# A change to a kernel

A Trainium2 kernel in Tile. Each change is traced through the code before it is run; then its result is given, and at the end why.

## The inputs

From the reference program:

~~~python
kernel_name = 'mk_gnn_preln_d1_gnn_r8_1a4c0d'
_drawn_inputs = setup_inputs
def setup_inputs(seed: int=0):
    np.random.seed(seed)
    _w = jnp.asarray
    def _rec_inputs():
        import jax
        import jax.numpy as jnp
        _gk = jax.random.key(seed)
        x = -0.0005121 + 1.001 * jax.random.normal(jax.random.fold_in(_gk, 1), (6250, 64), jnp.float32)
        _s = jax.random.randint(jax.random.fold_in(_gk, 2), (100000,), 0, 6250, jnp.int32)
        _d = jax.random.randint(jax.random.fold_in(_gk, 3), (100000,), 0, 6250, jnp.int32)
        _loop = jnp.arange(6250, dtype=jnp.int32)
        src = jnp.concatenate([_s, _d, _loop])
        dst = jnp.concatenate([_d, _s, _loop])
        _o = jnp.argsort(dst, stable=True)
        src = src[_o]
        dst = dst[_o]
        edge_attr_64 = -8.16379e-05 + 0.999858 * jax.random.normal(jax.random.fold_in(_gk, 12), (206250, 64), jnp.float32)
        return (x, src, dst, edge_attr_64)
    x, src, dst, edge_attr_64 = _rec_inputs()
    def _L0_gnn_setup():
        import jax, jax.numpy as jnp
        import numpy as np
        N_NODES = 6250
        N_EDGES = 200000
        HID = 64
        key = jax.random.key(seed)
        ks = jax.random.split(key, 8)
        node_feat = jax.random.normal(ks[0], (N_NODES, HID), dtype=jnp.float32)
        edge_feat = jax.random.normal(ks[1], (N_EDGES, HID), dtype=jnp.float32)
        src = jax.random.randint(ks[2], (N_EDGES,), 0, N_NODES, dtype=jnp.int32)
        dst = jax.random.randint(ks[3], (N_EDGES,), 0, N_NODES, dtype=jnp.int32)
        s1 = 1.0 / np.sqrt(HID)
        s2 = 1.0 / np.sqrt(2 * HID)
        W1 = jax.random.uniform(ks[4], (HID, 2 * HID), jnp.float32, -s1, s1)
        b1 = jax.random.uniform(ks[5], (2 * HID,), jnp.float32, -s1, s1)
        W2 = jax.random.uniform(ks[6], (2 * HID, HID), jnp.float32, -s2, s2)
        b2 = jax.random.uniform(ks[7], (HID,), jnp.float32, -s2, s2)
        return {'node_feat': node_feat, 'edge_feat': edge_feat, 'src': src, 'dst': dst, 'W1': W1, 'b1': b1, 'W2': W2, 'b2': b2}
    _L0_gnn_all = _L0_gnn_setup()
    _L0_gnn_in = {k: v for k, v in _L0_gnn_all.items() if k in ('W1', 'b1', 'W2', 'b2')}
    del _L0_gnn_all
    return {'x': x, 'src': src, 'dst': dst, 'edge_attr_64': edge_attr_64, 'L0_gnn_W1': _L0_gnn_in['W1'], 'L0_gnn_b1': _L0_gnn_in['b1'], 'L0_gnn_W2': _L0_gnn_in['W2'], 'L0_gnn_b2': _L0_gnn_in['b2']}
def setup_inputs(seed=0):
    import zlib
    import numpy as np
    out = dict(_drawn_inputs(seed))
    spreads = {}
    factors = {'L0_gnn_b1': 7.07, 'L0_gnn_b2': 3.761}
    for name, (base, spread) in spreads.items():
        noise = np.random.default_rng([zlib.crc32(name.encode()), seed]).standard_normal(out[name].shape)
        drawn = base * np.exp(spread * noise) if base else spread * noise
        out[name] = jnp.asarray(drawn.astype(out[name].dtype))
    for name, factor in factors.items():
        out[name] = (out[name] * factor).astype(out[name].dtype)
    return out
~~~

## The kernel

This version passes the check below. Parts that the changes do not touch are left out, as marked.

~~~python
from contextlib import ExitStack
import concourse.bass as bass
import concourse.tile as tile
from concourse import mybir
from concourse.bass import ds
from concourse.masks import make_identity
from concourse._compat import with_exitstack
F32 = mybir.dt.float32
BF16 = mybir.dt.bfloat16
I32 = mybir.dt.int32
I16 = mybir.dt.int16
AF = mybir.ActivationFunctionType
OP = mybir.AluOpType
AX = mybir.AxisListType
PSUM = bass.MemoryType.PSUM
P = 128
N = 6250
E = 206250
D = 64
# ... lines 20 to 22 left out
J = 8
G = -(-E // (P * J))
GN = 256
GB = 2
W = 42
CN = 42
JQ = 4
JP = 3
CT = JQ * JP
CE = CT * P
CQ = JP * P
QS = (0, 8, 19, 21)
WQ = 21
QP = 32
assert WQ <= QP and JQ * QP == 128 and QS[-1] + WQ == CN
# ... lines 38 to 44 stand in the diff
LO_BITS = 7
# ... lines 46 to 60 stand in the diff
FAR = 16383
ST = 6
STEPS = BT // ST
# ... lines 64 to 70 stand in the diff
NR = GN * P * J // L1 // P
# ... lines 72 to 87 stand in the diff
    dram = ctx.enter_context(tc.tile_pool(name="dram", bufs=1, space=bass.MemoryType.DRAM))
    ps = ctx.enter_context(tc.tile_pool(name="ps", bufs=2, space=PSUM))
    work = ctx.enter_context(tc.tile_pool(name="work", bufs=2))
    small = ctx.enter_context(tc.tile_pool(name="small", bufs=1))
    table = dram.tile([HI * P, D], F32, name="table")
    packed = dram.tile([QA * 2 * P * J, 1], I32, name="packed")
# ... lines 94 to 100 stand in the diff
    order = tc.manual_schedule()
    order.__enter__()
    firsts_i = small.tile([P, NR], I32, name="firsts_i")
    nc.sync.dma_start(firsts_i.unsqueeze(2), dst_g.rearrange("q h (r k) -> q (h r) k", k=L1)[:, :, 0:1])
    src = pr.tile([P, GA * J], I32, name="src")
    nc.scalar.dma_start(src, src_t[:, :GA * J])
    dstn = pr.tile([P, 2, P * J], I32, name="dstn")
    nc.sync.dma_start(dstn, dst_g)
    firstp_i = small.tile([1, GP], I32, name="firstp_i")
    nc.scalar.dma_start(firstp_i.rearrange("o (q h k) -> o q h k", h=2, k=1),
                        dst_g[GA // 2:G // 2, :, 0:1].unsqueeze(0))
    xl = consts.tile([P, HI + 1, D], F32, tag="x", name="xl")
    nc.sync.dma_start(xl[:, :HI - 1, :], x[:N - N % P, :].rearrange("(h l) d -> l h d", l=P))
    nc.gpsimd.memset(xl[:, HI - 1, :], 0.0)
    nc.sync.dma_start(xl[:N % P, HI - 1, :], x[N - N % P:, :])
# ... lines 116 to 119 left out
    starts = small.tile([1, NT * RC], F32, name="starts")
    nc.vector.memset(starts, 0.0)
    ones = consts.tile([P, P], F32, name="ones")
# ... lines 123 to 132 left out
    nc.gpsimd.iota(iota_hw, pattern=[[HW, IC + 1]], base=0, channel_multiplier=0,
                   allow_small_or_imprecise_dtypes=True)
    iota_v = pr.tile([P, P], F32, name="iota_v")
    nc.gpsimd.iota(iota_v, pattern=[[V, P]], base=-HW, channel_multiplier=0,
                   allow_small_or_imprecise_dtypes=True)
    nfirst = small.tile([P, IC], F32, name="nfirst")
    nc.gpsimd.iota(nfirst, pattern=[[HW, IC]], base=0, channel_multiplier=V,
                   allow_small_or_imprecise_dtypes=True)
    ident = consts.tile([P, P], F32, name="ident")
    make_identity(nc, ident)
    iota = consts.tile([P, WR], F32, name="iota")
    nc.gpsimd.iota(iota, pattern=[[1, WR]], base=0, channel_multiplier=0,
                   allow_small_or_imprecise_dtypes=True)
    iota_lo = consts.tile([P, P], BF16, name="iota_lo")
    nc.gpsimd.iota(iota_lo, pattern=[[1, P]], base=0, channel_multiplier=0,
                   allow_small_or_imprecise_dtypes=True)
# ... lines 149 to 153 left out
    for k, of in enumerate((1.0 - W, 0.5, WQ - 0.5, SPAN - 0.5)):
        nc.gpsimd.memset(edge_w[:, k:k + 1], of)
    needed = small.tile([1, GP], F32, name="needed")
    nc.gpsimd.iota(needed, pattern=[[31, GP]], base=NEED_P, channel_multiplier=0,
                   allow_small_or_imprecise_dtypes=True)
    begins_i = pr.tile([P, NC], I32, name="begins_i")
    nc.gpsimd.iota(begins_i, pattern=[[CV, NC]], base=P, channel_multiplier=-1)
    row_e = small.tile([1, JQ], F32, name="row_e")
    nc.gpsimd.iota(row_e, pattern=[[CQ, JQ]], base=0, channel_multiplier=0, allow_small_or_imprecise_dtypes=True)
# ... lines 163 to 167 left out
    nc.gpsimd.iota(iota_q, pattern=[[CN, CQ]], base=CN - 1, channel_multiplier=0)
    select = consts.tile([P, W], F32, name="select")
    nc.gpsimd.memset(select, 1.0)
    for q in range(JQ):
        part = select[q * QP:(q + 1) * QP, :]
        nc.gpsimd.affine_select(part, part, pattern=[[1, W]], compare_op=OP.is_equal, fill=0.0, base=-QS[q],
                                channel_multiplier=-1)
        nc.gpsimd.affine_select(part, part, pattern=[[0, W]], compare_op=OP.is_ge, fill=0.0, base=WQ - 1,
                                channel_multiplier=-1)
# ... lines 177 to 195 left out
    pf = ps.tile([P, IC], F32, tag="po", name="pf", bufs=1)
# ... lines 197 to 207 left out
    def gather(rows, source, index, op=OP.bypass):
# ... lines 209 to 216 left out
    def seek(i0, n):
        for i in range(i0, i0 + n):
            inrow = small.tile([P, L1], BF16, name="inrow", bufs=2)
            nc.scalar.activation(inrow, rows_of[i], AF.Sign, bias=nhalf[:, i:i + 1], accum_out=first[:, i, 1:2])
    def place(i0, n):
        to = first[:, i0:i0 + n, 0]
        nc.vector.scalar_tensor_tensor(to, first[:, i0:i0 + n, 1], -0.5, middle[:, i0:i0 + n],
                                       op0=OP.mult, op1=OP.add)
        nc.vector.tensor_scalar(first_i[:, i0:i0 + n], to, float(EA), None, op0=OP.min)
    rel = consts.tile([P, NT * RC, JQ, JP], BF16, name="rel")
    dst_p = consts.tile([P, GP, J], I32, name="dst_p")
    rel_p = dst_p.bitcast(F32)
# ... lines 229 to 235 left out
    def chunk_starts(c0, c1, tag="po", bufs=1):
        px = ps.tile([P, GN], F32, tag=tag, name="pstart", bufs=bufs)
        for i in range(IC):
            a, z = max(-(-i * P // CV), c0), min(-(-(i + 1) * P // CV), c1)
            if a < z:
                nc.tensor.matmul(px[:1, a - c0:z - c0], first[:, i, 0:1], begins[:, a:z], start=True, stop=True)
        known["s", c0] = px
    def chunk_rows(c0, c1):
        px = known.pop(("s", c0))
        s = starts[:, c0:c1]
        nc.vector.tensor_scalar(s, px[:1, :c1 - c0], float(G * P * J - CE), None, op0=OP.min)
        nc.vector.tensor_copy(starts_i[:, c0:c1], s)
    def chunk_columns(t0, t1, tag="po", bufs=1):
        px = ps.tile([P, NT + 1], F32, tag=tag, name="pcols", bufs=bufs)
        n = (t1 - t0) * RC
        assert n <= JP * RC
        quarters = late.tile([P, JP * RC, JQ], F32, tag="dstq", bufs=2, name="quarters")[0:1, :n]
        nc.vector.tensor_tensor(quarters, starts[:, t0 * RC:t1 * RC].unsqueeze(2).to_broadcast([1, n, JQ]),
                                row_e.unsqueeze(1).to_broadcast([1, n, JQ]), op=OP.add)
        rows = [(t, quarters[:, (t - t0) * RC:(t - t0 + 1) * RC, :]) for t in range(t0, t1)]
        if t0 == 0:
            rows.append((NT, row_n))
        for t, of in rows:
            nc.tensor.matmul(px[:, t:t + 1], of.rearrange("o c q -> o (c q)"), ones[0:1, 0:1], start=True, stop=True)
        known["t", t0] = px
    def chunk_index(t0, t1):
        px = known.pop(("t", t0))
        nc.vector.tensor_copy(cols_i[:, t0:t1], px[:, t0:t1])
        nc.vector.tensor_scalar(cols[:, t0:t1], px[:, t0:t1], -float(CN), float(CN * EA), op0=OP.mult, op1=OP.add)
        if t0 == 0:
            nc.vector.tensor_copy(cols[:, NT:], px[:, NT:])
    pvs = {}
    dsts = {}
    def fetch_dst(t):
        dsts[t] = late.tile([P, CQ], I32, tag="dstq", bufs=2, name="dstq")
        gather(dsts[t], dst_g.rearrange("q h (k o) -> (q h k) o", o=1), cols_i[:, t:t + 1])
    def chunk_nodes(t):
        dst = dsts.pop(t)
        relq = dst.bitcast(F32)
        nc.vector.tensor_scalar(relq, dst, cols[:, NT:], float(CN * RC * t), op0=OP.subtract, op1=OP.subtract)
        nc.vector.scalar_tensor_tensor(relq, iota_q, cols[:, t:t + 1], relq, op0=OP.subtract, op1=OP.max)
        known["n", t] = relq
    def chunk_turn(t):
        relq = known.pop(("n", t)).rearrange("r (p k) -> r k p", k=JP)
        pt = ps.tile([P, JP, P], F32, tag="po", name="pdst", bufs=1)
        for k in range(JP):
            nc.tensor.transpose(pt[:, k, :], relq[:, k, :], ident)
        nc.scalar.activation(rel[:, t * RC:(t + 1) * RC].rearrange("p c q k -> p (c q) k"),
                             pt.rearrange("p k r -> p r k"), AF.Copy)
    feats = {}
    bases = {}
    bank = ps.tile([P, GB * D], F32, name="bank", bufs=1)
    nc.vector.memset(bank, 0.0)
    units = []
    for b in range(NW):
        c0, c1 = (start[b] // CN, min(start[b + 1], NS) // CN)
        units += [(b, c, min(c1 - c, GB)) for c in range(c0, c1, GB)]
    assert sum(n for _, _, n in units) == NC
    def load(u):
        if u >= len(units):
            return
        _, c, n = units[u]
        at = nc.values_load_multi_w_load_instructions(
            starts_i[0:1, c:c + n], engines=[mybir.EngineType.SP], min_val=0, max_val=G * P * J - CE,
            skip_runtime_bounds_check_because="sums of edges before, at most that by a min")[1]
        feats[u] = [work.tile([P, CT, D], F32, name="feat", bufs=4) for _ in range(n)]
        for k in range(n):
            nc.sync.dma_start(feats[u][k].rearrange("p (q k) d -> p q (k d)", q=JQ),
                              edge[ds(at[k], CE), :].rearrange("(q p k) d -> p q (k d)", p=P, k=JP))
    hot_of = {}
# ... lines 306 to 312 stand in the diff
                                iota[:, :WQ].unsqueeze(1).to_broadcast([P, n * CT, WQ]), op=OP.is_equal)
    def chunk_sum(u):
        n = units[u][2]
        hot, feat = hot_of.pop(u), feats.pop(u)
        for i in range(n):
            for k in range(JP):
                for q in range(JQ):
                    j = q * JP + k
                    nc.tensor.matmul(bank[q * QP:q * QP + WQ, i * D:(i + 1) * D], hot[:, i, j, :], feat[i][:, j, :],
                                     start=(k == 0), stop=(k == JP - 1))
        by_node[u] = work.tile([P, GB, D], F32, name="by_node")
        nc.scalar.activation(by_node[u][:, :n].rearrange("p c d -> p (c d)"), bank[:, :n * D], AF.Copy)
        load(u + 2)
    def chunk_place(u):
        b, c, n = units[u]
        o = (NX * V if b == SB else 0) - start[b]
        of = by_node.pop(u)
        for i in range(n):
            a = (c + i) * CN + o
            nc.tensor.matmul(pvs[b][0][i * D:(i + 1) * D, a:a + CN], of[:, i, :], select, start=False, stop=False)
    to_add = []
    done_at = [0] * G
    def add_sums():
        for g, pa in to_add:
            for b in range(GB):
                done_at[g + b] = max(made)
                to = agg[:, ds(bases.pop(g + b), W)]
                nc.vector.tensor_tensor(to, to, pa[:, b, :], op=OP.add)
# ... lines 341 to 356 stand in the diff
        got = nc.values_load_multi_w_load_instructions(
            base_i[0:1, g:g + n], engines=[mybir.EngineType.DVE], min_val=0, max_val=N - 1,
            skip_runtime_bounds_check_because="clamped to 0 .. N - 1 where base_i is written")[1]
        bases.update({g + i: got[i] for i in range(n)})
    xh = xl[:, :HI, :]
    stat = late.tile([P, 4, HI], F32, name="stat")
    mean, var, rs, t = (stat[:, k, :] for k in range(4))
    thirds = [(0, 16), (16, 32), (32, HI)]
    squares = {}
    def wide(a, h0, h1):
        return a[:, h0:h1].unsqueeze(2).to_broadcast([P, h1 - h0, D])
    def norm_mean():
        nc.vector.tensor_reduce(mean, xh, AX.X, OP.add)
        nc.vector.tensor_scalar(mean, mean, 1.0 / D, None, op0=OP.mult)
# ... lines 371 to 382 stand in the diff
    def norm_scale():
        nc.vector.reciprocal(rs, t)
        nc.vector.tensor_tensor(t, rs, rs, op=OP.mult)
        nc.vector.tensor_tensor(t, t, var, op=OP.mult)
        nc.vector.tensor_scalar(t, t, -0.5, 1.5, op0=OP.mult, op1=OP.add)
        nc.vector.tensor_tensor(rs, rs, t, op=OP.mult)
# ... lines 389 to 395 stand in the diff
        nc.vector.tensor_tensor(xh[:, h0:h1], xh[:, h0:h1], h3[:, h0:h1, :D], op=OP.subtract)
        nc.scalar.activation(h3[:, h0:h1, D:2 * D], xh[:, h0:h1], AF.Copy)
    def norm_c(k):
        h0, h1 = thirds[k]
        nc.vector.tensor_tensor(h3[:, h0:h1, 2 * D:], xh[:, h0:h1], h3[:, h0:h1, D:2 * D], op=OP.subtract)
    for i in range(6):
        fetch_row(i)
    srcf = src.bitcast(F32)
    nc.scalar.activation(srcf, src, AF.Copy)
    srcv = srcf.rearrange("p (q h j) -> p q h j", h=2, j=J)
    for h in range(2):
        pt = ps.tile([P, J, P], F32, tag="pc", name="psrc")
        for j in range(J):
            nc.tensor.transpose(pt[:GA // 2, j, :], srcv[:, :, h, j], ident)
        nc.scalar.activation(srcl[:GA // 2, h].rearrange("q p j -> q j p"), pt[:GA // 2], AF.Copy)
    firstp = small.tile([1, GP], F32, name="firstp")
    nc.vector.tensor_copy(firstp, firstp_i)
    pe = ps.tile([P, GP], F32, tag="po", name="pe", bufs=1)
    nc.tensor.matmul(pe, ones[0:1, :], firstp, start=True, stop=True)
    nc.scalar.activation(row2[:, GA:], pe, AF.Copy)
    nc.vector.tensor_scalar(begins_i, begins_i, P - 1, None, op0=OP.bitwise_and)
    nc.vector.tensor_scalar(begins, begins_i, 0, None, op0=OP.is_equal)
# ... lines 418 to 422 left out
    seek(0, 6)
    norm_mean()
    place(0, 3)
    for i in range(6, 11):
        fetch_row(i)
    for k in range(3):
        norm_center(k)
        seek(6 + k, 1)
    place(3, 3)
    for k in range(3):
# ... lines 433 to 439 stand in the diff
    nc.sync.dma_start(w1s[:D, :], w1)
    nc.sync.dma_start(w1s[D:, :], w1)
    w2s = consts.tile([HID, D], F32, name="w2s")
    nc.sync.dma_start(w2s, w2)
    b1s = consts.tile([HID, 1], F32, name="b1s")
    nc.sync.dma_start(b1s, b1.rearrange("(p o) -> p o", o=1))
    b2s = consts.tile([NP, D], F32, name="b2s")
    nc.sync.dma_start(b2s, b2.partition_broadcast(NP))
# ... lines 448 to 453 stand in the diff
    behind = small.tile([P, IC], F32, name="behind")
    words_of = {}
    def fetch_words(i0, n, p, index):
        words_of[i0] = late.tile([P, 2, SLOTS + 1], I32, name="words", bufs=2)
        for i in range(n):
            gather(words_of[i0][:p, i, :], packed[:, :], index[i])
    def fetch_pair(i0):
        n = min(2, IC - i0)
        fetch_words(i0, n, P, [first_i[:, i:i + 1] for i in range(i0, i0 + n)])
    unpacked = {}
    def unpack(i0, n, p, base):
        words = words_of.pop(i0)
        klo = late.tile([P, 2, SLOTS], I32, name="klo")
        khi = late.tile([P, 2, SLOTS + 1], I32, name="khi")
        nc.vector.tensor_scalar(klo[:p, :n], words[:p, :n, :SLOTS], P - 1, None, op0=OP.bitwise_and)
        nc.vector.tensor_scalar(khi[:p, :n], words[:p, :n], LO_BITS, None, op0=OP.logical_shift_right)
        klof = klo.bitcast(F32)
        nc.scalar.activation(klof[:p, :n], klo[:p, :n], AF.Copy)
        khif = late.tile([P, 2, SLOTS + 1], F32, name="khif")
        nc.vector.tensor_tensor(khif[:p, :n], khi[:p, :n], base.unsqueeze(2).to_broadcast([p, n, SLOTS + 1]),
                                op=OP.subtract)
        unpacked[i0] = klof, khif
    def turn(i0, n, p, cols):
        klof, khif = unpacked.pop(i0)
        pk = ps.tile([P, 2, 2, P], F32, tag="po", name="pk", bufs=1)
        for i in range(n):
            nc.tensor.transpose(pk[:, 0, i, :p], klof[:p, i, :], ident[:p, :p])
            nc.tensor.transpose(pk[:, 1, i, :p], khif[:p, i, :SLOTS], ident[:p, :p])
        pk = pk.rearrange("s k i p -> s k (i p)")
        for a, z, col in cols:
            nc.scalar.activation(keys[:, :, col:col + z - a, :],
                                 pk[:, :, a:z].unsqueeze(3).to_broadcast([P, 2, z - a, 2]), AF.Copy)
        if i0 < IC:
            nc.scalar.activation(behind[:, i0:i0 + n], khif[:, :n, SLOTS], AF.Copy)
    def unpack_pair(i0):
        n = min(2, IC - i0)
        unpack(i0, n, P, nbase[:, i0:i0 + n])
    def turn_pair(i0):
        n = min(2, IC - i0)
        end = min(n * P, NWIN - i0 * P)
        mid = min(max(SB * BT - i0 * P, 0), end)
        turn(i0, n, P, [(a, z, i0 * P + a + o) for a, z, o in ((0, mid, 0), (mid, end, NX)) if a < z])
    second_n = consts.tile([1, NX], I32, name="second_n")
    second_b = small.tile([NX, 1], F32, name="second_b")
    def second_flags():
        fl = small.tile([P, 3, IC], F32, name="fl")
        rank, tmp, one = (fl[:, k, :] for k in range(3))
        flag = small.tile([P, IC], BF16, name="flag")
        nc.vector.tensor_scalar(tmp, behind, 0.0, None, op0=OP.is_ge)
        nc.vector.scalar_tensor_tensor(flag, behind, float(SPAN), tmp, op0=OP.is_lt, op1=OP.mult)
        nc.vector.tensor_scalar(first[:, :, 2], first[:, :, 0], float(SLOTS), float(EA), op0=OP.add, op1=OP.min)
        nc.vector.tensor_scalar(first[:, :, 1], nbase, float(SPAN), None, op0=OP.add)
        nc.vector.tensor_scalar(one, nfirst, float(DUMP), None, op0=OP.subtract)
        prk = ps.tile([P, IC], F32, tag="po", name="prk", bufs=1)
        nc.tensor.matmul(prk, below, flag, start=True, stop=False)
        for i in range(IC - 1):
            nc.tensor.matmul(prk[:, i + 1:], onesb, flag[:, i:i + 1].to_broadcast([P, IC - 1 - i]),
                             start=False, stop=(i == IC - 2))
# ... lines 512 to 518 stand in the diff
        px, pn = pxn[:, :2], pxn[:, 2:]
        for i in range(IC):
            nc.tensor.matmul(px[:NX, :], pick[:, i, :], first[:, i, 1:3], start=(i == 0), stop=(i == IC - 1))
        for i in range(IC):
            nc.tensor.matmul(pn[:1, :], one[:, i:i + 1], pick[:, i, :], start=(i == 0), stop=(i == IC - 1))
        return lambda: second_words(px, pn)
    def second_words(px, pn):
        second_i = small.tile([NX, 1], I32, name="second_i")
        nc.vector.tensor_copy(second_i, px[:NX, 1:2])
        nc.vector.tensor_scalar(second_b, px[:NX, 0:1], float(SPAN), None, op0=OP.subtract)
        nc.vector.tensor_scalar(second_n, pn[:1, :], float(DUMP), float(DUMP), op0=OP.add, op1=OP.min)
        queue.insert(0, (WORDS_US / 2, lambda: fetch_words(IC, 1, NX, [second_i[:, :]])))
# ... lines 531 to 543 stand in the diff
        nc.vector.tensor_reduce(bad[:, 6:9], bad[:, :6].rearrange("p (n k) -> p n k", k=2), AX.X, OP.add)
        nc.vector.tensor_tensor(needed, row2[0:1, GA:], needed, op=OP.is_lt)
        nc.vector.tensor_reduce(found[:, 3:4], needed, AX.X, OP.max)
        pb = ps.tile([P, 3], F32, tag="po", name="pb", bufs=1)
        nc.tensor.matmul(pb, ones, bad[:, 6:9], start=True, stop=True)
        known["b"] = pb
    odd_i = small.tile([1, 1], I32, name="odd_i")
    def limits_found():
        pb = known.pop("b")
        nc.vector.tensor_scalar(found[:, 0:1], pb[:1, 0:1], 0.0, None, op0=OP.is_gt)
        nc.vector.tensor_scalar(found[:, 1:3], pb[:1, 1:3], 2.0 * EA, None, op0=OP.not_equal)
        nc.vector.tensor_reduce(found[:, 4:5], found[:, :4], AX.X, OP.add)
        nc.vector.tensor_copy(odd_i, found[:, 4:5])
# ... lines 557 to 563 stand in the diff
            for k, (hot, iota_k) in enumerate(zip(hots, (iota_lo, iota_key))):
                m = hot.shape[2] // 2
                nc.vector.tensor_tensor(
                    hot.rearrange("p t (m o) -> p t m o", o=2),
                    iota_k.rearrange("p (m o) -> p m o", o=2).unsqueeze(1).to_broadcast([P, 2 * ST, m, 2]),
                    keys[:, k, t:t + 2 * ST, :].unsqueeze(2).to_broadcast([P, 2 * ST, m, 2]), op=OP.is_equal)
        hot_lo, hot_key = (hot[:, s % 2 * ST:(s % 2 + 1) * ST, :] for hot in hots)
        pc = ps.tile([P, 2, 512], F32, tag="pc", name="pc")
        for j in range(ST):
            k, m = divmod(j, ST // 2)
            nc.tensor.matmul(pc[:, k, m * K:(m + 1) * K], hot_lo[:, j, :], hot_key[:, j, :K],
                             start=True, stop=True)
        nc.scalar.activation(
# ... lines 577 to 606 stand in the diff
        n = min(4, NX - k)
        node = nc.values_load_multi_w_load_instructions(
            second_n[0:1, k:k + n], engines=[mybir.EngineType.DVE], min_val=0, max_val=DUMP,
            skip_runtime_bounds_check_because="sums of a node's number and 0, at most DUMP by a min")[1]
        for j in range(n):
            to = agg[:, ds(node[j], V)]
            nc.vector.tensor_tensor(to, to, tail[:, (k + j) * V:(k + j + 1) * V], op=OP.add)
    xs = consts.tile([P, HI + 1, D], F32, tag="x", name="xs")[:NP].rearrange("p (b k) d -> p b k d", k=2)
    assert 2 * NB == HI + 1
    def residual(b0, b1):
        b = b0
        while b < b1:
            z = b + 1
            while z < b1 and pairs[z] == pairs[b]:
# ... lines 621 to 634 left out
        ph = ps.tile([P, BN], F32, tag="po", name="ph", bufs=1)
# ... lines 636 to 639 left out
        po = ps.tile([P, 2, D], F32, tag="po", name="po", bufs=1)
# ... lines 641 to 652 left out
    def load_h(g):
        parts_of[g] = work.tile([P, J, D], F32, name="pfeat", bufs=4)
        nc.sync.dma_start(parts_of[g].rearrange("p j d -> p (j d)"),
                          edge[g * P * J:(g + 1) * P * J, :].rearrange("(p j) d -> p (j d)", j=J))
    queue = []
    pool = [0.0]
    def fetch_h(g):
        if g not in parts_of:
            load_h(g)
        for j in range(J):
            queue.append((GATHER_US, lambda j=j: gather(
                parts_of[g][:, j, :], table[:, :], src_p[:, (g - GA) * J + j:(g - GA) * J + j + 1], OP.add)))
        queue.append((0.0, lambda: fetched.setdefault(g, pool[0])))
    fetched = {}
    def pool_until(us):
        while queue and pool[0] <= us:
            cost, f = queue.pop(0)
            pool[0] += cost
            f()
    def features_h(g):
        read_bases(g, GB)
        sum_groups(g, [parts_of.pop(g + b) for b in range(GB)])
        for b in range(GB):
            if g + 4 + b < G:
                fetch_h(g + 4 + b)
    fetch_pair(0)
    for g in range(GA, GA + 2):
        load_h(g)
    for i in range(11, IC):
# ... lines 682 to 687 stand in the diff
    chunk_columns(0, 2, "pc", 2)
    turn_pair(0)
    seek(9, 3)
# ... lines 691 to 740 stand in the diff
    def clock(n):
        return n * HEAD_US if n < STEPS else STEPS * HEAD_US + (n - STEPS) * STEP_US
# ... lines 743 to 749 stand in the diff
    def at(step, f, *a):
        later.setdefault(step, []).append(lambda: f(*a))
    def mlp(m, n):
        for k, f in ((0, mlp_hidden), (2, mlp_product), (6, mlp_add), (7, mlp_store)):
# ... lines 754 to 764 stand in the diff
        def f():
            add_sums()
            for m in range(NW, NB):
                if (start[m + 1] + 30) * (E / N) <= upto * P * J and m not in queued:
# ... lines 769 to 776 stand in the diff
        if b >= 2 and s == 5:
# ... lines 778 to 790 stand in the diff
        if n >= 3:
            if h_next < G and fetched.get(h_next + 1, 1e9) + LAND_US <= clock(n):
                features_h(h_next)
# ... lines 794 to 800 stand in the diff
        for f in later[n]:
            f()
    add_sums()
    add_products(NW - 2)
    rest = ready + [NW - 2]
    final = [u for u, unit in enumerate(units) if unit[0] == NW - 1]
    for u in final[:2]:
        chunk_hot(u)
    parts = max(2 * len(rest), len(final) + 1) + 2
    for k in range(parts):
        multiply(NW - 1, (k + 1) / parts if k < parts - 1 else 1.0 - 1.0 / HI)
        if k < len(final):
            if k + 2 < len(final):
                chunk_hot(final[k + 2])
            chunk_sum(final[k])
        if 1 <= k <= len(final):
            chunk_place(final[k - 1])
        m, odd_part = divmod(k, 2)
# ... lines 819 to 843 left out
    with tc.If(odd > 0):
        nc.vector.memset(agg, 0.0)
        dst2 = counts[0].rearrange("p h n -> p (h n)").bitcast(I32)[:, :2 * P * J].rearrange("p (h k) -> p h k", h=2)
        nc.sync.dma_start(dst2, dst_g)
        top = small.tile([P, 2], F32, name="top")
        for which in (OP.min, OP.max):
            nc.vector.tensor_reduce(top, dst2, AX.X, which)
            diag2 = work.tile([P, P, 2], F32, tag="feat", bufs=4, name="diag2")
            nc.vector.tensor_tensor(diag2, ident.unsqueeze(2).to_broadcast([P, P, 2]),
                                    top.unsqueeze(1).to_broadcast([P, P, 2]), op=OP.mult)
            pe2 = ps.tile([P, GN], F32, tag="po", name="pe2", bufs=1)
            nc.tensor.matmul(pe2, ones, diag2.rearrange("p q h -> p (q h)"), start=True, stop=True)
            if which == OP.min:
                nc.vector.tensor_copy(row2, pe2[:, :G])
                nc.vector.tensor_scalar(base_i, row2[0:1, :], 0.0, float(N - 1), op0=OP.max, op1=OP.min)
        wide = small.tile([1, G], F32, name="wide")
        nc.vector.tensor_tensor(wide, pe2[0:1, :G], row2[0:1, :], op=OP.subtract)
        wide_i = small.tile([1, G], I32, name="wide_i")
        nc.vector.tensor_scalar(wide_i, wide, float(WR), None, op0=OP.add)
        nc.vector.tensor_scalar(wide_i, wide_i, WR_BITS, None, op0=OP.arith_shift_right)
        with tc.For_i(0, G, 1) as g:
            feat = work.tile([P, J, D], F32, tag="pfeat", bufs=4, name="feat2")
            hsrc = work.tile([P, J, D], F32, tag="pfeat", bufs=4, name="hsrc")
            nc.sync.dma_start(feat.rearrange("p j d -> p (j d)"),
                              edge.rearrange("(g p j) d -> g p (j d)", p=P, j=J)[ds(g, 1), :, :]
# ... lines 869 to 874 stand in the diff
            nc.vector.tensor_tensor(left, dst_1, row2[:, ds(g, 1)].to_broadcast([P, J]), op=OP.subtract)
            for j in range(J):
                gather(hsrc[:, j, :], table[:, :], index[:, j:j + 1])
            first_n = nc.values_load(base_i[0:1, ds(g, 1)], engines=[mybir.EngineType.DVE],
                                     min_val=0, max_val=N - 1)
            more = nc.values_load(wide_i[0:1, ds(g, 1)], min_val=0, max_val=N // WR + 1)
            with tc.For_i(0, more, 1) as w:
                hot = work.tile([P, J, WR], F32, tag="hotr", bufs=1, name="hotr")
                nc.vector.tensor_tensor(hot, left.unsqueeze(2).to_broadcast([P, J, WR]),
                                        iota.unsqueeze(1).to_broadcast([P, J, WR]), op=OP.is_equal)
                nc.vector.tensor_scalar(left, left, float(WR), None, op0=OP.subtract)
                pr2 = ps.tile([D, WR], F32, tag="po", name="pr2", bufs=1)
                for j in range(J):
                    nc.tensor.matmul(pr2, feat[:, j, :], hot[:, j, :], start=(j == 0), stop=False)
                    nc.tensor.matmul(pr2, hsrc[:, j, :], hot[:, j, :], start=False, stop=(j == J - 1))
                at = nc.s_assert_within(first_n + w * WR, 0, N + W - 1)
                nc.vector.tensor_tensor(agg[:D, ds(at, WR)], agg[:D, ds(at, WR)], pr2, op=OP.add)
        for b in range(NB):
            for f in (mlp_hidden, mlp_product, mlp_add, mlp_store):
                f(b)
def kernel(x, src, dst, edge_attr_64, L0_gnn_W1, L0_gnn_b1, L0_gnn_W2, L0_gnn_b2):
# ... lines 896 to 919 left out
    args = [nc.dram_tensor(f"in_{k}", a.shape, mybir.dt.from_np(a.dtype), kind="ExternalInput").ap()
            for k, a in arrays.items()]
    args.append(nc.dram_tensor("out_y", (N, D), F32, kind="ExternalOutput").ap())
# ... lines 923 to 926 left out
~~~

## The check

Each version is built for the chip and then run in the instruction-level simulator with its race detector on. The run must end, and the outputs must be finite and agree with the reference within bounds. A version can fail by a data race, a semaphore race, a deadlock, NaN or inf, wrong values, a read of memory that it has not written, or a refusal by the build. The simulator fills memory that was never written with NaN and refuses most reads of bytes that still belong to an earlier tile. Tile gives a tile its slot at its first write; tiles of one tag take their slots in the order in which the code first writes them, while other ready work may be reordered; a deadlock over slots is found when the kernel is built.

## Change 1, to the kernel above

~~~diff
--- before.py
+++ after.py
@@ -38,7 +38,7 @@
 WR = 128
 WR_BITS = 7
 ACOLS = N + W + WR
-GP = 26
+GP = 24
 GA = G - GP
 EA = GA * P * J
 HI = 49
@@ -46,15 +46,15 @@
 V = 3
 SLOTS = 128
 K = V * HI
-NX = 14
+NX = 12
 BT = 84
 BN = V * BT
 NW = 22
-NWIN = NW * BT - NX
+NWIN = NW * BT
 NS = NWIN * V
 IC = -(-NWIN // P)
 NB = NW - (NS - N) // BN
-SB = 6
+SB = 8
 DST_BITS = 13
 KEY_BITS = DST_BITS - LO_BITS
 SPAN = V << KEY_BITS
@@ -64,7 +64,7 @@
 assert STEPS % 2 == 0
 NC = NS // CN
 CV = CN // V
-assert NC * CN == NS and BN % CN == 0 and NX * V == CN and CV * V == CN
+assert NC * CN == NS and BN % CN == 0 and CV * V == CN and NX % ST == 0
 RC = P // JQ
 NT = -(-NC // RC)
 L1 = 256
@@ -72,16 +72,16 @@
 QA = 96
 assert QA > GA // 2
 DUMP = N + 2
-HEAD_US = 2.0
-STEP_US = 1.45
-GATHER_US = 2.05
-WORDS_US = 2.5
+HEAD_US = 1.7
+STEP_US = 1.35
+GATHER_US = 2.12
+WORDS_US = 2.6
 LAND_US = 4.0
 NEED_P = N - 31 * GP - 6
 @with_exitstack
 def gnn_kernel(ctx: ExitStack, tc: tile.TileContext, x, src_t, dst_t, dst_g, edge, w1, b1, w2, b2, out):
     nc = tc.nc
-    start = [b * BN - (NX * V if b > SB else 0) for b in range(NB)] + [N]
+    start = [b * BN for b in range(NB)] + [N]
     pairs = [(start[b + 1] - start[b]) // 2 for b in range(NB)]
     assert max(pairs) == NP and 2 * sum(pairs) == N
     consts = ctx.enter_context(tc.tile_pool(name="consts", bufs=1))
@@ -94,7 +94,7 @@
     agg = consts.tile([P, ACOLS], F32, name="sums")
     keys = consts.tile([P, 2, NWIN + NX, 2], BF16, name="keys")
     h3 = consts.tile([P, HI, 3 * D], BF16, name="h3")
-    counts = [consts.tile([P, HI, BN], BF16, name="counts0")]
+    counts = [consts.tile([P, HI, BN + NX * V], BF16, name="counts0")]
     late = ctx.enter_context(tc.tile_pool(name="late", bufs=1))
     pools = [tc.tile_pool(name=n, bufs=1, reuse_waits="tile") for n in ("lists", "other")]
     pr = pools[0].__enter__()
@@ -306,7 +306,7 @@
     by_node = {}
     def chunk_hot(u):
         _, c, n = units[u]
-        hot_of[u] = work.tile([P, 2688 // 4], F32, name="hot")[:, :GB * CT * WQ].rearrange("p (c j w) -> p c j w", c=GB, j=CT)
+        hot_of[u] = work.tile([P, GB, CT, WQ], F32, name="hot")
         nc.vector.tensor_tensor(hot_of[u][:, :n].rearrange("p c j w -> p (c j) w"),
                                 rel[:, c:c + n].rearrange("p c q k -> p (c q k)").unsqueeze(2)
                                 .to_broadcast([P, n * CT, WQ]),
@@ -341,16 +341,15 @@
         to_add.clear()
     def sum_groups(g, tiles):
         pa = bank[:, :GB * W].rearrange("p (b w) -> p b w", b=GB)
-        hot = work.tile([P, GB, J, W], F32, tag="hot", name="hotp")
-        nc.vector.tensor_tensor(hot, rel_p[:, g - GA:g - GA + GB, :].unsqueeze(3).to_broadcast([P, GB, J, W]),
-                                iota[:, :W].unsqueeze(1).unsqueeze(1).to_broadcast([P, GB, J, W]),
-                                op=OP.is_equal)
         for b in range(GB):
+            hot = work.tile([P, J, W], F32, tag="hot", name="hotp")
+            nc.vector.tensor_tensor(hot, rel_p[:, g - GA + b, :].unsqueeze(2).to_broadcast([P, J, W]),
+                                    iota[:, :W].unsqueeze(1).to_broadcast([P, J, W]), op=OP.is_equal)
             for j in range(J):
                 k = j % 2 * D
-                nc.tensor.matmul(pa[k:k + D, b, :], tiles[b][:, j, :], hot[:, b, j, :],
+                nc.tensor.matmul(pa[k:k + D, b, :], tiles[b][:, j, :], hot[:, j, :],
                                  start=(j < 2), stop=(j >= J - 2))
-        sum_p = work.tile([P, GB, W], F32, name="sum_p")
+        sum_p = work.tile([P, GB, W], F32, name="sum_p", bufs=1)
         nc.scalar.activation(sum_p, pa, AF.Copy)
         to_add.append((g, sum_p))
     def read_bases(g, n):
@@ -371,12 +370,13 @@
     def norm_center(k):
         h0, h1 = thirds[k]
         nc.vector.tensor_tensor(xh[:, h0:h1], xh[:, h0:h1], wide(mean, h0, h1), op=OP.subtract)
-        part = late.tile([P, HI // 3 + 1, D], F32, name="part", bufs=2)
-        nc.scalar.activation(part[:, :h1 - h0], xh[:, h0:h1], AF.Square)
+        part = counts[0].rearrange("p h n -> p (h n)").bitcast(F32)[:, h0 * D:h1 * D]
+        part = part.rearrange("p (h d) -> p h d", d=D)
+        nc.scalar.activation(part, xh[:, h0:h1], AF.Square)
         squares[k] = part
     def norm_var(k):
         h0, h1 = thirds[k]
-        nc.vector.tensor_reduce(var[:, h0:h1], squares.pop(k)[:, :h1 - h0], AX.X, OP.add)
+        nc.vector.tensor_reduce(var[:, h0:h1], squares.pop(k), AX.X, OP.add)
     def norm_root():
         nc.vector.tensor_scalar(var, var, 1.0 / D, EPS, op0=OP.mult, op1=OP.add)
         nc.scalar.activation(t, var, AF.Sqrt)
@@ -389,7 +389,7 @@
     def norm_h(k):
         h0, h1 = thirds[k]
         nc.vector.scalar_tensor_tensor(xh[:, h0:h1], xh[:, h0:h1], 0.0, wide(rs, h0, h1), op0=OP.max, op1=OP.mult)
-        nc.sync.dma_start(table[h0 * P:h1 * P, :].rearrange("(h l) d -> l h d", l=P), xh[:, h0:h1])
+        nc.sync.dma_start(table.rearrange("(l h) d -> l h d", l=P)[:, h0:h1, :], xh[:, h0:h1])
         nc.scalar.activation(h3[:, h0:h1, :D], xh[:, h0:h1], AF.Copy)
     def norm_b(k):
         h0, h1 = thirds[k]
@@ -433,7 +433,7 @@
         norm_var(k)
     norm_root()
     pools[0].__exit__(None, None, None)
-    counts.append(ctx.enter_context(pools[1]).tile([P, HI, BN], BF16, name="counts1"))
+    counts.append(ctx.enter_context(pools[1]).tile([P, HI, BN + NX * V], BF16, name="counts1"))
     nbase = small.tile([P, IC], F32, name="nbase")
     nc.vector.tensor_scalar(nbase, nfirst, float(1 << KEY_BITS), None, op0=OP.mult)
     w1s = consts.tile([P, HID], F32, name="w1s")
@@ -448,6 +448,10 @@
     src_p = consts.tile([P, GP * J], I32, name="src_p")
     nc.sync.dma_start(src_p, src_t[:, GA * J:])
     nc.sync.dma_start(dst_p, dst_t.rearrange("p (g j) -> p g j", j=J)[:, GA:, :])
+    def table_rows(index, tmp):
+        nc.vector.tensor_scalar(tmp, index, LO_BITS, None, op0=OP.logical_shift_right)
+        nc.vector.tensor_scalar(index, index, P - 1, None, op0=OP.bitwise_and)
+        nc.vector.scalar_tensor_tensor(index, index, float(HI), tmp, op0=OP.mult, op1=OP.add)
     def find_groups():
         nc.vector.tensor_scalar(base_i[:, GA:], row2[0:1, GA:], 0.0, float(N - 1), op0=OP.max, op1=OP.min)
         nc.vector.tensor_tensor(rel_p, dst_p, row2[:, GA:].unsqueeze(2).to_broadcast([P, GP, J]), op=OP.subtract)
@@ -512,7 +516,7 @@
         return lambda: second_ranks(flag, prk, rank, one)
     def second_ranks(flag, prk, rank, one):
         nc.vector.scalar_tensor_tensor(rank, prk, 1.0, flag, op0=OP.add, op1=OP.mult)
-        pick = late.tile([P, IC, NX], F32, tag="part", bufs=2, name="pick")
+        pick = late.tile([P, IC, NX], F32, tag="part", name="pick")
         nc.vector.tensor_tensor(pick, rank.unsqueeze(2).to_broadcast([P, IC, NX]),
                                 iota[:, 1:NX + 1].unsqueeze(1).to_broadcast([P, IC, NX]), op=OP.is_equal)
         pxn = ps.tile([P, 2 + NX], F32, tag="po", name="pxn", bufs=1)
@@ -531,13 +535,13 @@
     bad = small.tile([P, 9], F32, name="bad")
     found = small.tile([1, 5], F32, name="found")
     def outside(k):
-        over = late.tile([P, 2048], BF16, tag="part", name="over", bufs=2)[:, :GP * J]
+        over = late.tile([P, NWIN + NX], BF16, tag="part", name="over")[:, :GP * J]
         nc.scalar.activation(over, rel_p.rearrange("p g j -> p (g j)"), AF.Relu, scale=1.0 if k else -1.0,
                              bias=edge_w[:, 0:1] if k else 0.0, accum_out=bad[:, k:k + 1])
     def inside(n):
         which, k = divmod(n, 2)
         a = (keys[:, 1, :, 0], rel[:, :NC].rearrange("p c q k -> p (c q k)"))[which]
-        over = late.tile([P, 2048], BF16, tag="part", name="over", bufs=2)[:, :a.shape[1]]
+        over = late.tile([P, NWIN + NX], BF16, tag="part", name="over")[:, :a.shape[1]]
         nc.scalar.activation(over, a, AF.Sign, scale=-1.0 if k else 1.0,
                              bias=edge_w[:, (1, 3 - which)[k]:(2, 4 - which)[k]], accum_out=bad[:, n + 2:n + 3])
     def limits():
@@ -557,7 +561,7 @@
     made = [0, 0]
     hots = []
     def count(b, s):
-        t = b * BT + s * ST
+        t = b * BT + s * ST + (NX if b > SB else 0)
         if s % 2 == 0:
             hots[:] = [work.tile([P, 2 * ST, P], BF16, name="hot_lo"),
                        work.tile([P, 2 * ST, K + 1], BF16, name="hot_key")]
@@ -577,30 +581,39 @@
             counts[b % 2][:, :, s * ST * V:(s + 1) * ST * V].rearrange("p h (k m) -> p h k m", k=2),
             pc[:, :, :ST // 2 * K].rearrange("p k (m h) -> p h k m", h=HI), AF.Copy)
     def open_pv(b, clear=False):
-        pvs[b] = [ps.tile([P, GN], F32, tag="pv", name="pv")[:, :BN], 0, clear]
+        pvs[b] = [ps.tile([P, 512], F32, tag="pv", name="pv")[:, :BN + (NX * V if b == SB else 0)], 0, clear, 0, HI]
         if clear:
             nc.tensor.matmul(pvs[b][0], onesb, zerob.to_broadcast([P, BN]), start=True, stop=False)
     def multiply(b, upto):
         if b not in pvs:
             open_pv(b)
-        pv, done, clear = pvs[b]
+        done = pvs[b][1]
         while done < 2 * HI and (done + max(done - HI, 0) * -0.5) < upto * 1.5 * HI:
-            h = done % HI
-            if done < HI:
-                nc.tensor.matmul(pv, h3[:, h, :2 * D], counts[b % 2][:, h, :], start=(h == 0 and not clear), stop=False)
-            else:
-                k = h % 2 * D
-                nc.tensor.matmul(pv[k:k + D, :], h3[:, h, 2 * D:], counts[b % 2][:, h, :], start=False,
-                                 stop=(h >= HI - 2))
+            product(b, done)
             done += 1
         pvs[b][1] = done
+    def multiply_to(b, wide, narrow):
+        for k, n in ((3, wide), (4, HI + narrow)):
+            while pvs[b][k] < n:
+                product(b, pvs[b][k])
+                pvs[b][k] += 1
+        pvs[b][1] = pvs[b][3] + pvs[b][4] - HI
+    def product(b, i):
+        pv, _, clear = pvs[b][:3]
+        h = i % HI
+        of = counts[b % 2][:, h, :pv.shape[1]]
+        if i < HI:
+            nc.tensor.matmul(pv, h3[:, h, :2 * D], of, start=(h == 0 and not clear), stop=False)
+        else:
+            k = h % 2 * D
+            nc.tensor.matmul(pv[k:k + D, :], h3[:, h, 2 * D:], of, start=False, stop=(h >= HI - 2))
     tail = work.tile([P, NX * V], F32, name="tail", bufs=1)
     def add_products(b):
-        pv, done, _ = pvs.pop(b)
+        pv, done = pvs.pop(b)[:2]
         assert done == 2 * HI
         o = NX * V if b == SB else 0
         at = agg[:, start[b]:]
-        nc.vector.tensor_tensor(at[:, :BN - o], at[:, :BN - o], pv[:, o:], op=OP.add)
+        nc.vector.tensor_tensor(at[:, :BN], at[:, :BN], pv[:, o:], op=OP.add)
         if b == SB:
             nc.vector.tensor_copy(tail, pv[:, :o])
     def add_seconds(k):
@@ -682,6 +695,8 @@
         fetch_row(i)
     place(6, 3)
     chunk_starts(0, 2 * RC, "pc", 2)
+    src_hi = late.tile([P, NWIN + NX], BF16, tag="part", name="src_hi").bitcast(I32)[:, :GP * J]
+    table_rows(src_p, src_hi)
     unpack_pair(0)
     chunk_rows(0, 2 * RC)
     load(0)
@@ -691,50 +706,51 @@
     norm_scale()
     chunk_index(0, 2)
     fetch_dst(0)
-    fetch_dst(1)
+    for k in range(3):
+        norm_h(k)
+    load(1)
+    for g in range(GA + 2, GA + 4):
+        load_h(g)
     todo = {}
     def then(k, f):
         todo[k] = f()
     before = {
-        0: [lambda: norm_h(0)],
-        1: [lambda: norm_h(1), lambda: seek(12, 3)],
-        2: [lambda: norm_h(2), lambda: load(1), lambda: load_h(GA + 2), lambda: load_h(GA + 3),
-            lambda: [fetch_h(g) for g in range(GA, GA + 4)]],
-        3: [lambda: chunk_nodes(0), lambda: place(9, 3)],
-        4: [lambda: place(12, 3), lambda: chunk_turn(0), lambda: open_pv(0, True)],
-        6: [lambda: norm_b(0)],
-        8: [lambda: norm_b(1)],
-        10: [lambda: norm_b(2)],
-        11: [find_groups, lambda: chunk_nodes(1)],
-        12: [lambda: chunk_turn(1)],
+        1: [lambda: seek(12, 3), lambda: chunk_nodes(0)],
+        2: [lambda: [fetch_h(g) for g in range(GA, GA + 4)], lambda: chunk_turn(0)],
+        3: [lambda: place(9, 3), lambda: open_pv(0, True)],
+        5: [lambda: place(12, 3)],
+        7: [lambda: norm_b(0)],
+        9: [lambda: norm_b(1)],
+        11: [lambda: norm_b(2)],
+        13: [find_groups],
         15: [lambda: norm_c(0)],
         17: [lambda: norm_c(1)],
         19: [lambda: norm_c(2)],
         52: [lambda: chunk_starts(2 * RC, NC)],
         56: [lambda: chunk_rows(2 * RC, NC), lambda: chunk_columns(2, NT)],
         60: [lambda: chunk_index(2, NT)],
-        61: [lambda: then(0, second_flags)],
-        64: [lambda: then(1, todo[0])],
-        68: [lambda: todo[1]()],
-        76: [lambda: unpack(IC, 1, NX, second_b)],
-        78: [lambda: turn(IC, 1, NX, [(0, NX, SB * BT)])],
-        88: [lambda: outside(0)],
-        90: [lambda: outside(1)],
-        104: [lambda: inside(0)],
-        106: [lambda: inside(1)],
-        108: [lambda: inside(2)],
-        110: [lambda: inside(3)],
-        114: [limits],
-        118: [limits_found],
+        84: [lambda: then(0, second_flags)],
+        87: [lambda: then(1, todo[0])],
+        91: [lambda: todo[1]()],
+        102: [lambda: unpack(IC, 1, NX, second_b)],
+        104: [lambda: turn(IC, 1, NX, [(0, NX, SB * BT)])],
+        110: [lambda: outside(0)],
+        112: [lambda: outside(1)],
+        116: [lambda: inside(0)],
+        118: [lambda: inside(1)],
+        120: [lambda: inside(2)],
+        122: [lambda: inside(3)],
+        126: [limits],
+        130: [limits_found],
     }
-    assert SB * STEPS > 78
+    assert SB * STEPS > 104
     for k in range(1, (IC + 1) // 2):
-        n = 6 * k
-        before.setdefault(n - 2, []).append(lambda k=k: queue.insert(0, (WORDS_US, lambda: fetch_pair(2 * k))))
-        before.setdefault(n + 6, []).append(lambda k=k: unpack_pair(2 * k))
-        before.setdefault(n + 7, []).append(lambda k=k: turn_pair(2 * k))
-    for t in range(2, NT):
-        n = 80 + 4 * t
+        n = 12 + 10 * k
+        before.setdefault(n - 10, []).append(lambda k=k: queue.insert(0, (WORDS_US, lambda: fetch_pair(2 * k))))
+        before.setdefault(n, []).append(lambda k=k: unpack_pair(2 * k))
+        before.setdefault(n + 1, []).append(lambda k=k: turn_pair(2 * k))
+    for t in range(1, NT):
+        n = 24 if t == 1 else 60 + 6 * t
         before.setdefault(n, []).append(lambda t=t: queue.insert(0, (GATHER_US, lambda: fetch_dst(t))))
         before.setdefault(n + 8, []).append(lambda t=t: chunk_nodes(t))
         before.setdefault(n + 9, []).append(lambda t=t: chunk_turn(t))
@@ -743,7 +759,12 @@
     for i, b in enumerate(range(0, NB, 5)):
         before.setdefault(60 + 12 * i, []).append(lambda b=b: residual(b, b + 5))
         before.setdefault(70 + 12 * i, []).append(lambda b=b: add_b2(b, b + 5))
-    last = NW * STEPS
+    steps = [(b, s) for b in range(NW) for s in range(STEPS + (NX // ST if b == SB else 0))]
+    first_step = [steps.index((b, 0)) for b in range(NW)]
+    last = len(steps)
+    SUMS, PLACES = (3, 7, 11), (7, 11, 13)
+    narrow_at = sorted(set(SUMS + PLACES))
+    wide_at = [s for s in range(1, STEPS) if s not in narrow_at]
     ready = []
     queued = set()
     later = {}
@@ -754,11 +775,15 @@
             at(n + k, f, m)
     for u, (b, c, _) in enumerate(units):
         i = u - min(v for v in range(u + 1) if units[v][0] == b)
-        n = (b + 1) * STEPS + 1 + 4 * i if b else 5 + 3 * i
-        if b < NW - 1:
-            at(n, chunk_hot, u)
-            at(n, chunk_sum, u)
-            at(n + 1, chunk_place, u)
+        if b == 0:
+            at(5 + 3 * i, chunk_hot, u)
+            at(5 + 3 * i, chunk_sum, u)
+            at(6 + 3 * i, chunk_place, u)
+        elif b < NW - 1:
+            n = first_step[b + 1]
+            at(n + PLACES[i], chunk_place, u)
+            at(n + SUMS[i], chunk_hot, u)
+            at(n + SUMS[i], chunk_sum, u)
     h_next = GA
     def add_later(n):
         upto = h_next
@@ -769,8 +794,7 @@
                     queued.add(m)
                     ready.append(m)
         at(n, f)
-    for n in range(last):
-        b, s = divmod(n, STEPS)
+    for n, (b, s) in enumerate(steps):
         for f in before.get(n, []):
             f()
         count(b, s)
@@ -778,13 +802,17 @@
             add_products(b - 2)
             if b - 2 > SB:
                 ready.append(b - 2)
-        if b >= 1 and s >= 1:
+        if b == 1 and s >= 1:
             multiply(b - 1, s / (STEPS - 1))
-        if b - 2 == SB and 6 <= s < 10:
+        if b >= 2 and 1 <= s < STEPS:
+            if b - 1 not in pvs:
+                open_pv(b - 1)
+            multiply_to(b - 1, *(-(-HI * sum(k <= s for k in of) // len(of)) for of in (wide_at, narrow_at)))
+        if b - 2 == SB and 6 <= s < 6 + -(-NX // 4):
             add_seconds((s - 6) * 4)
-            if s == 9:
+            if s == 5 + -(-NX // 4):
                 ready[:0] = range(SB + 1)
-        if s in (0, 7) and ready:
+        if s in (0, 8) and ready:
             mlp(ready.pop(0), n)
         for f in later.pop(n, []):
             f()
@@ -794,7 +822,7 @@
                 h_next += GB
                 add_later(n + 5)
             if n == 3:
-                pool[0] = clock(n)
+                pool[0] = clock(n - 1)
             pool_until(clock(n) + LAND_US)
     pool_until(2 * last * STEP_US)
     for n in sorted(later):
@@ -869,6 +897,8 @@
                               .rearrange("o p f -> (o p) f"))
             index = work.tile([P, J], I32, name="index", bufs=1)
             nc.sync.dma_start(index, src_t[:, ds(g * J, J)])
+            index_hi = work.tile([P, J], I32, name="index_hi", bufs=1)
+            table_rows(index, index_hi)
             dst_1 = work.tile([P, J], I32, name="dst_1", bufs=1)
             nc.sync.dma_start(dst_1, dst_t[:, ds(g * J, J)])
             left = work.tile([P, J], F32, name="left", bufs=1)
~~~

### Trace

1. Hunks in order.
- GP 24 (G = 202, GA = 178, EA = 182272); NX 12, NWIN 1848, NS 5544, IC 15, NB 25, SB 8; NC 132, RC 32, NT 5; timing constants.
- `start[b]` = 252b.
- `counts0/1` widen to BN + 36 = 288 columns.
- `hot` gets its exact shape; `hotp` one per group; `sum_p` bufs=1.
- `norm_center` squares go into a F32 view of `counts[0]`.
- `table` written with row = l·49 + h; `table_rows` remaps `src_p` and the fallback `index`.
- Tag "part" falls to bufs=1 (`src_hi`, `pick`, `over`).
- `count` shifts t by NX past SB; `pv` becomes [P, 512]; `multiply_to`, `product`; `add_products` adds BN columns.
- `before`, pair and dst schedules move; `steps` has 310 entries; chunk steps SUMS/PLACES; `add_seconds` three calls.

2. Shapes. NB = 22 − (5544 − 6250)//252 = 22 + 3 = 25; last block 6048..6250. IC = ceil(1848/128) = 15. `keys` has 1860 columns. Block 21 last t = 1764 + 78 + 12 = 1854, +6 = 1860: fits. Block 8 has 16 steps, t 672..767, counts columns up to 16·18 = 288. `turn_pair`: mid at 672 (pair i0 = 4 holds windows 512..767), later windows move up 12; seconds sit at 672..683. Block 9 starts at 756 + 12 = 768, window 756, node 2268 = start[9]. Indices agree.

3. `chunk_place`: `o = 36 - start[8]` for b = 8, a = 36..246, +42 = 288. `add_products` adds `pv[:, 36:]` (252 columns) and copies `pv[:, :36]` to `tail` [P, 36]. Units per block: 6 chunks, 3 units, matching three SUMS entries. `pv` [P, 512] fp32 is one bank, as the padded [P, 256] was.

4. Squares view: 49·288·2 B = 7056 fp32 per partition; use ends at 3136. Each third is written by `activation` before `norm_var` reads it. `count(0, s)` later writes the same tile, so the dependency is tracked. Even blocks read 252 columns they wrote; block 8 (counts[0]) writes all 288; `counts1` columns past 252 are never read, since `of` is cut to `pv.shape[1]`.

5. Table. Node n = h·128 + l goes to row l·49 + h; `table_rows` forms (n & 127)·49 + (n >> 7), at most 127·49 + 48 = 6271 < 6272, exact in fp32. `src_hi`: 1860 bf16 = 930 int32 ≥ 192. `src_p` is loaded by DMA before the remap; the other gathers outside the fallback read `dst_g` or `packed`. The `scalar_tensor_tensor` has int32 operands with mult/add, in0 and in1 both at partition 0; whether the builder accepts int32 there, the Trainium skill does not say beyond conversion to fp32. `gather` itself is left out.

6. Data availability. pair k: fetch queued at 2 + 10k, unpack 12 + 10k, turn 13 + 10k. Pair k first key column 256k (+12): k = 1 needed at step 42, turned 23; k = 7 column 1804 needed near step 300, turned 83. `second_flags` at 84 follows the last `behind` write at 83. Seconds turned at 104, block 8 begins at step 112. `words_of.pop` needs the queue to have run: `pool_until` runs while pool ≤ clock + 4; pool advances in step with the clock (16 gathers ≈ 34 µs per group pair), and the inserted item is at the head, so ten steps (≥ 13 µs) suffice. Pair 1 fetch reads `first_i[2:4]`, placed early; pair 5 (index 10, 11) after `place(9, 3)`; pair 7 index 14 after `place(12, 3)` at 5.

7. rel. t = 1 fetch at 24, turned 33; chunks 32.. belong to block 5, summed at step 84+. t = 2: n = 72, after `chunk_index(2, NT)` at 60; chunk 64 is block 10. t = 4 turned at 93. `inside(1)` reads rel at 120. `dstq` bufs=2: quarters (56), dst2 (72, released 81), dst3 (78, released 87), dst4 (84): two alive at most.

8. Accumulation order in `pv`. wide_at = 1,2,4,5,6,8,9,10,12; narrow_at = 3,7,11,13. At s = 1 product 0 carries `start=True` over all 128 partitions and all columns, setting every bit; narrow products and `chunk_place` come later with `start=False`. At s = 13: wide 49, narrow 49, done = 49 + 98 − 49 = 98. `chunk_place` at s = 13 sits in `later`, after the `stop=True` products; the earlier schedule placed at s = 2, 6, 10, before them. The Trainium skill, PSUM page, states `last_mm` has no effect and bits stay set, so the sums stay right. A simulator objection to accumulating after stop cannot be seen from the printed lines. Also narrow h = 47/48 come after wide ends at s = 12. Block 0 uses `multiply`, with places at 6, 9, 12; block 21 uses `multiply` after the loop with the five-item list indexed safely.

9. Shared `bank`. At s = 7 the order is place(u0), hot(u1), sum(u1); at 11 place(u1), sum(u2); at 13 place(u2). `by_node` has 2 slots, two alive at most. `chunk_sum` and `sum_groups` each finish their groups and copy out before the other is emitted. In `sum_groups` b = 1 `start` clears bits of finished b = 0 data only, as before.

10. `sum_p` bufs=1: is it rewritten before `add_sums` reads it? `add_later(n + 5)` reads it at n + 5. The next `features_h` needs `fetched[h_next + 1] + 4 ≤ clock`. Groups GA..GA+3 are queued together, 16.96 µs each; pairs are 33.9 µs apart on the pool clock, over 20 steps. Since `pool_until` runs at most about 6.6 µs ahead and only moves with the clock, pair times never bunch within 5 steps. 12 pairs ≈ 407 µs plus about 30 µs of inserts = 440 µs, while clock(309) = 23.8 + 295·1.35 ≈ 422. The last pair: pool starts at 3.4; inserts 7·2.6 + 4·2.12 + 1.3 = 28; 192·2.12 = 407; end ≈ 438 > 422. So the last `features_h` does not fire in the loop.

11. What follows the loop? Printed: `pool_until(2 * last * STEP_US)`, `for n in sorted(later)`, `add_sums()`; old lines 794–800 are all shown in the diff, and no `features_h` appears. Earlier constants: 26·8·2.05 = 426 + 7·2.5 + 3·2.05 + 1.25 + 6 = 457, against clock(307) = 28 + 293·1.45 = 453, also short, yet passing. Resolution: lines 819–843, left out, must finish the remaining groups; these feed nodes in block 24 (NEED_P + 31·22 ≈ 6182). The shortfall grows from one pair to one pair: pair 11 ends near 404 + 4 < 422 and fires. Same count. With bufs=1 the last pair follows the printed `add_sums()`, so the slot is free by then.

12. Space. counts grow 2·3528 B; "part" shrinks from 2·4352 to 3720; "hot" from 2·2688 to 2·2016; keys +96; sum_p −336; src, GA-sized tiles slightly up. Net near +1 KiB; the total cannot be formed.

13. Data limits. NX = 12 seconds: window of 3 nodes, mean 99 edges, sd about 10, overflow past 128 about 0.25 % of 1848 ≈ 5, under 12. Chunks still cover 42 nodes on the 42 grid, QS unchanged. NEED_P = 5500 ≤ NS; group 178 starts near node 5523. A breach leads to the fallback, whose `index` is remapped too.

14. No fault is certain. Riskiest: `sum_p` single slot, closed by the 34 µs pair spacing against `add_later(n + 5)`; the place after `stop`, closed by inert `last_mm`; SBUF margin unknown. A pass is forecast.

Verdict before the run: it passes the check (chance of passing: 62 in 100).

### Result

The version deadlocked.

~~~text
DeadlockException: Deadlock detected!
Tile feat_2972 (needed by I-2974, InstDMACopy from kernel.py::303) is waiting for a slot of tag 'feat' (without tag= or offset=, a tile's tag is its name) of pool 'work' (bufs=4); all of that tag's slots are held by feat_2619, feat_2620, feat_2740, feat_2741.
Tile pdst_2913 (needed by I-2914, InstMatmult from kernel.py::282) is waiting for a slot of tag 'po' of pool 'ps' (bufs=1); all of that tag's slots are held by pxn_2882.
Tile hot_lo_3014 (needed by I-3016, InstTensorTensor from kernel.py::570) is waiting for a slot of tag 'hot_lo' (without tag= or offset=, a tile's tag is its name) of pool 'work' (bufs=2); all of that tag's slots are held by hot_lo_2862, hot_lo_2979.
If the tiles on a line above must be live at the same time, raise bufs= for their tag or give some of them another tag.
  line 953, in kernel: with tile.TileContext(nc) as tc:
~~~

## Trying a fix

The tag `po` has one slot. At step 87 `second_ranks` fills pxn_2882, which `second_words` reads only at step 91. The new schedule `60 + 6 * t` puts `chunk_turn(3)` at 78 + 9 = 87, behind it, so TensorE stops at pdst_2913. The matmuls of `count` at step 87 stay behind that, so hot_lo_2862, filled at step 86, is not released. VectorE then stops at step 90 on hot_lo_3014, before the step 91 work that would free pxn_2882. The `feat` wait follows from the stalled sums. A repair must keep other `po` tiles out of 84 to 91: with `50 + 11 * t` the turns fall at 81, 92 and 103. The same slip stands at 52 to 56, where `turn_pair(8)` comes at 53; `chunk_starts` moves to 54.

~~~diff
--- before.py
+++ after.py
@@ -727,5 +727,5 @@
         17: [lambda: norm_c(1)],
         19: [lambda: norm_c(2)],
-        52: [lambda: chunk_starts(2 * RC, NC)],
+        54: [lambda: chunk_starts(2 * RC, NC)],
         56: [lambda: chunk_rows(2 * RC, NC), lambda: chunk_columns(2, NT)],
         60: [lambda: chunk_index(2, NT)],
@@ -751,5 +751,5 @@
         before.setdefault(n + 1, []).append(lambda k=k: turn_pair(2 * k))
     for t in range(1, NT):
-        n = 24 if t == 1 else 60 + 6 * t
+        n = 24 if t == 1 else 50 + 11 * t
         before.setdefault(n, []).append(lambda t=t: queue.insert(0, (GATHER_US, lambda: fetch_dst(t))))
         before.setdefault(n + 8, []).append(lambda t=t: chunk_nodes(t))
~~~

The `po` tiles held over steps are then 54 to 56, 56 to 60, 84 to 87, 87 to 91 and 126 to 130, with no turn inside any of them. Fetches at 72, 83 and 94 keep within two `dstq` slots, and `rel` is complete at 103, before block 10 sums chunk 64 onwards. No tile is added. The risk is a second fault that the early stop hid: the one-slot `sum_p`, the later placements, or the fallback. Chance of passing: 69 in 100.

The patched version stopped with an error in the simulator.

~~~text
RuntimeError: I-1505: start=False matmul into pv_1087 outside an open accumulation group in that PSUM bank (none started, already stopped, or the data belongs to another group): missing start=True?
~~~

### A second try, on top of the first

The first fault is gone: the build ended, and the simulator ran until another fault, hidden by the deadlock, showed. I-1505 adds into pv_1087 with `start=False` when no group is open. From the second block on, `PLACES` puts the third `chunk_place` at s = 13. That call stands in `later`, so it follows `multiply_to`, which at s = 13 brings the narrow products to h = 47 and 48, whose `stop=True` closes both halves. Trace step 8 saw this order. The ids fit the block 1 tile, opened at step 29 and placed at step 41. The third placement has to fall after its sum at 11 and before 13, so 12 serves. Since `narrow_at` is built from `PLACES`, it must keep 13, or the wide products would run past the stop.

~~~diff
--- before.py
+++ after.py
@@ -763,6 +763,6 @@
     first_step = [steps.index((b, 0)) for b in range(NW)]
     last = len(steps)
-    SUMS, PLACES = (3, 7, 11), (7, 11, 13)
-    narrow_at = sorted(set(SUMS + PLACES))
+    SUMS, PLACES = (3, 7, 11), (7, 11, 12)
+    narrow_at = sorted(set(SUMS + (STEPS - 1,)))
     wide_at = [s for s in range(1, STEPS) if s not in narrow_at]
     ready = []
~~~

`narrow_at` stays 3, 7, 11, 13, so the wide products end at 12 and the closing narrow ones stand alone at 13. All three placements of blocks 1 to 20 then meet an open group. Block 0 places at 6, 9 and 12 before its stop, and block 21 places before its last products. No tile is added, and each `by_node` is written a step before. A later fault, in values or a race, could still be hidden. Chance of passing: 70 in 100.

The patched version passed the check.

The runs confirm that the deadlock is gone and that the check passes; the patched version was not run on a chip. Both faults are cured, the second for the check, as trn2 ignores the stop flag. Two turns of `pdst` come later. "A repair must keep other `po` tiles out of 84 to 91" is too strict: having VectorE read pxn_2882 ahead of its `hot_lo` write at step 90 would break the same cycle. The 54 hunk was not tested alone; "The same slip" overstates it, as `chunk_rows` precedes `count` at 56. "before 13" is not forced: placing at 13 ahead of `multiply_to` would serve. "a step before" is false for `PLACES` 7 and 11, four steps after their sums.

## Why change 1 failed

A tile of a one-slot tag keeps its slot until its last use, read or write, is done, and a hand-ordered engine cannot pass the instruction that waits. Before the change, spacing protected `po`: `second_*` at 61, 64, 68, the last `turn_pair` at 49, `chunk_turn` at 97, 101, 105.

The simulator takes these `start=False` matmuls only into an open group. The earlier placements at s = 2, 6, 10 came ahead of the stopping products at s = 13.

On a chip. The build stops while the instructions are being ordered, so no program exists and nothing reaches a chip.

The trace in hindsight. No step listed the tiles of tag "po", although steps 6 and 7 handled the moved schedules. Step 7 wrote "dst3 (78, released 87)", which places `chunk_turn(3)` at 87, and closed on "two alive at most" for `dstq` only. Step 6 checked `second_flags` at 84 for data order and skipped steps 87 and 91.

The unchecked assumption was that a moved function needs only its inputs, not a free slot.

Step 8 did name the second fault: it put `chunk_place` at s = 13 behind the `stop=True` products and noted that an objection by the simulator could not be seen. Step 14 then closed it "by inert `last_mm`". That answers for the values on trn2, not for the check, which refused the order once the build ended.

Step 14's "No fault is certain" was therefore false. Step 7 has a slip that does not bear on either fault: `inside(1)` runs at 118 and reads `keys`, and the reader of `rel` at 120 is `inside(2)`. The numbered terms of step 12 sum to +488 bytes, not near +1 KiB. The single slot of `sum_p` remains in the patched version, which passed.

To carry over. When steps of a hand-ordered schedule are renumbered, list the tiles of each tag, those with `bufs=1` first, from first write to last read by step number. Where a further first write of a tag finds all its slots held, check whether the releasing engine reaches the read before it needs a slot that only the stalled engine frees. List each accumulation group in the same way, and keep every `start=False` matmul that the simulator takes only into an open group between its start and its stop, even where the chip ignores the stop flag.
